# A change to a kernel

A Trainium2 kernel in raw Bass. Each change is traced through the code before it is run; then its result is given, and at the end why.

## The inputs

From the reference program:

~~~python
kernel_name = 'mk_flamingo_gated_d1_seqx_r8_214b67'
~~~

The reference program's inputs, by name, type and shape:

~~~text
x: float32 [32, 64, 256]
ctx_2048: float32 [32, 64, 256]
g_xattn: float32 [1]
g_ffn: float32 [1]
L0_xattn_Wq: float32 [512, 64]
L0_xattn_Wkv: float32 [1024, 64]
L0_xattn_Wout: float32 [64, 512]
L0_xattn_bout: float32 [64]
L0_ffn_gate_w: float32 [8, 256]
L0_ffn_w1: float32 [8, 128, 256]
L0_ffn_w2: float32 [8, 256, 128]
L0_ffn_w3: float32 [8, 128, 256]
L0_ffn_ws1: float32 [128, 256]
L0_ffn_ws2: float32 [256, 128]
L0_ffn_ws3: float32 [128, 256]
~~~

## The kernel

This version passes the check below. Parts that the changes do not touch are left out, as marked.

~~~python
from contextlib import ExitStack
import numpy as np
import concourse.bass as bass
from concourse import mybir
F32 = mybir.dt.float32
F32R = mybir.dt.float32r
ALU = mybir.AluOpType
ACT = mybir.ActivationFunctionType
AX = mybir.AxisListType
P = 128
B, C, N = 32, 64, 256
HEADS, DH = 8, 64
E_ROUTED, INTER = 8, 128
EXPERTS = E_ROUTED + 1
D = N
PAIRS = B // 2
JB = N // P
DB = D // P
EPS = 1e-5
CHUNK = 512
TILES = CHUNK // P
CHUNKS = B * C // CHUNK
W_COLS = EXPERTS * (2 * DB * INTER + D)
W_STEP = W_COLS // B
RING = ["G0", "G1", "U0", "G2", "G3", "S0", "S1", "S2", "S3", "U1", "S4", "S5", "S6", "S7"]
RN = len(RING)
K_ID, K_HEAD, K_PAIR, K_FOLD, K_DEN, K_RANK = 0, 128, 136, 648, 712, 776
K_COLS = 784
def constants():
    k = np.zeros((P, K_COLS), np.float32)
    k[:, K_ID:K_ID + P] = np.eye(P)
    for h in range(HEADS):
        k[C + h, K_HEAD + h] = 1
        row = 32 * (h % 4) + h // 4
        at = K_PAIR + P * (h // 2) + C * (h % 2)
        k[row, at:at + C] = 1
    k[:, K_FOLD:K_FOLD + C] = np.vstack([np.eye(C), np.eye(C)])
    k[:, K_DEN:K_DEN + 32] = 1
    k[:, K_DEN + 1] = 0
    k[:, K_DEN + 32 + 1] = 1
    k[:, K_RANK:K_RANK + E_ROUTED] = E_ROUTED - np.arange(E_ROUTED)
    return k
def need(eng, sem, value):
    if not isinstance(value, int) or value > 0:
        eng.wait_ge(sem, value)
def build(nc, x, ctx_in, g_xattn, g_ffn, wq, wk, wv, woT, bout, gateT, w_all, consts, out):
    with ExitStack() as stack:
        def sb(name, shape, dt=F32):
            return stack.enter_context(nc.sbuf_tensor(name, shape, dt))
        def bank(name):
            return stack.enter_context(nc.psum_tensor(name, [P, 512], F32))
        def sem(name):
            return stack.enter_context(nc.semaphore(name))
        kst = sb("kst", [P, K_COLS])
        ident_r = sb("ident_r", [P, P], F32R)
        pair_r = sb("pair_r", [P, HEADS // 2, P], F32R)
        mhl = sb("mhl", [P, HEADS, P], F32R)
        nhl = sb("nhl", [P, HEADS, C], F32R)
        gates = sb("gates", [P, 2])
        tg = sb("tg", [P, 2])
# ... lines 61 to 70 left out
        x1 = sb("x1", [P, PAIRS, D])
# ... lines 72 to 82 left out
        def attn_sb(name, shape, dt=F32):
            return attention.enter_context(nc.sbuf_tensor(name, shape, dt))
# ... lines 85 to 99 left out
        ex = [attn_sb(f"ex{h}", [P, JB, N]) for h in range(HEADS)]
        wq2, wk2, wv2 = (ex[h].rearrange("p b (k c) -> p (b k) c", c=2 * C).rearrange("p k (r c) -> p k r c", r=2) for h in range(3))
        wo = ex[3][:, 0, :].rearrange("p (k c) -> p k c", c=C)
        os_ = [attn_sb(f"os{q}", [P, HEADS // 2, N]) for q in range(2)]
        rz = attn_sb("rz", [P, N])
        rzh = attn_sb("rzh", [P, N], F32R)
        rzl = attn_sb("rzl", [P, N], F32R)
        acc = attn_sb("acc", [P, N])
        xr = attn_sb("xr", [P, N])
        ps = [bank("ps0"), bank("ps1")]
        pt = [bank("pt0"), bank("pt1")]
        po = [bank("po0"), bank("po1")]
        pz, pm = bank("pz"), bank("pm")
        setup_in = sem("setup_in")
        small_in = sem("small_in")
        w_in = [sem(f"w_in{q}") for q in range(2)]
        consts_done = sem("consts_done")
# ... lines 117 to 141 left out
        mt_done = sem("mt_done")
        st_done = sem("st_done")
        exp_done = sem("exp_done")
        av_done = sem("av_done")
        z_done = sem("z_done")
        os_done = sem("os_done")
        recip_done = sem("recip_done")
        rzh_done = sem("rzh_done")
        rzl_done = sem("rzl_done")
        rb_done = sem("rb_done")
        mul_done = sem("mul_done")
        add_done = sem("add_done")
        sum_done = sem("sum_done")
        y_done = sem("y_done")
        xr_done = sem("xr_done")
        res_done = sem("res_done")
        bnt_done = sem("bnt_done")
# ... lines 159 to 167 left out
        lg_done = sem("lg_done")
# ... lines 169 to 182 left out
        def body_loop(eng, step, finish):
            step(0, 0)
            step(0, 1)
            with eng.Fori(1, PAIRS - 1) as it:
                step(it, 0)
                step(it, 1)
            step(PAIRS - 1, 0)
            step(PAIRS - 1, 1)
            finish()
        def known(v, limit):
            return not isinstance(v, int) or v < limit
        block = attention.enter_context(nc.Block())
        @block.sync
        def _(sp):
            def load(b, q, b_after):
                need(sp, xn_done, b_after)
                for r in (0, C):
                    sp.dma_start(raw_x[q][r:r + C, :], x[bass.ds(b, 1), :, :].rearrange("o c n -> (o c) n")).then_inc(x_in[q], 16)
                need(sp, cl_done, b_after)
                for r in (0, C):
                    sp.dma_start(raw_c[q][r:r + C, :], ctx_in[bass.ds(b, 1), :, :].rearrange("o c n -> (o c) n")).then_inc(c_in[q], 16)
            for t, w in ((wq2, wq), (wk2, wk), (wv2, wv)):
                for r in range(2):
                    sp.dma_start(t[:, :, r, :], w.rearrange("(k p) c -> p k c", p=P)).then_inc(setup_in, 16)
            sp.dma_start(wo[:, :, :], woT.rearrange("(k p) c -> p k c", p=P)).then_inc(setup_in, 16)
            sp.dma_start(kst[:, :], consts).then_inc(setup_in, 16)
            load(0, 0, 0)
            load(1, 1, 0)
            for t, g in enumerate((g_xattn, g_ffn)):
                sp.dma_start(gates[:, t:t + 1], g.rearrange("(a o) -> a o", a=1).broadcast_to([P, 1])).then_inc(small_in, 16)
            for r in (0, C):
                sp.dma_start(bo[r:r + C, :], bout.rearrange("(c o) -> c o", o=1)).then_inc(small_in, 16)
            sp.dma_start(gate_t[:, :, :], gateT.rearrange("(k p) e -> p k e", p=P)).then_inc(small_in, 16)
            def step(it, p):
                s = 2 * it + p
                need(sp, wl_done, s - 1)
                sp.dma_start(w_raw[p][:, :], w_all[:, bass.ds(s * W_STEP, W_STEP)]).then_inc(w_in[p], 16)
                if known(s + 2, B):
                    load(s + 2, p, s + 1)
                if p == 0:
                    need(sp, res_done, 2 * it)
                    sp.dma_start(xr[:, :], x[bass.ds(2 * it, 2), :, :].rearrange("b c n -> (b c) n")).then_inc(xr_in, 16)
            body_loop(sp, step, lambda: None)
        @block.tensor
        def _(pe):
            pe.wait_ge(setup_in, 16 * 8)
            for h in range(HEADS):
                r, k = DH * (h % 2), h // 2
                pe.matmul(ps[h % 2][:, P * k:P * k + P], wk2[r:r + DH, k, :, :].rearrange("d r c -> d (r c)"),
                          wq2[r:r + DH, k, :, :].rearrange("d r c -> d (r c)"), start=True, stop=True)
            for h in range(HEADS):
                r, k = DH * (h % 2), h // 2
                mm = pe.matmul(pt[h % 2][:, C * k:C * k + C], wv2[r:r + DH, k, :, :].rearrange("d r c -> d (r c)"),
                               wo[r:r + DH, k, :], start=True, stop=True)
            mm.then_inc(mprod_done, 1)
            pe.wait_ge(mhl_done, 4)
            pe.wait_ge(consts_done, 3)
# ... lines 240 to 268 left out
            def max_rows(b, free_sem, free_at):
                need(pe, max_done, 8 * b + 8)
                need(pe, free_sem, free_at)
                for ib in range(JB):
                    mm = pe.matmul(pm[:, P * ib:P * ib + P], nmax[:, ib, :], ident_r[:, :], start=True, stop=True)
                mm.then_inc(mt_filled, 1)
            def scores(s, p, h):
                if h == 0:
                    need(pe, xl_done, s + 1)
                    need(pe, mt_done, s + 1)
                    need(pe, gs_done, 4 * s + 4)
                need(pe, exp_done, 8 * s + h - 1)
                for jb in range(JB):
                    js = slice(P * jb, P * jb + P)
                    pe.matmul(pt[h % 2][:, N * jb:N * jb + N], ghl[p][:, h, js], xh[p][:, :], start=True, stop=False)
                    mm = pe.matmul(pt[h % 2][:, N * jb:N * jb + N], ghs[p][:, h, js], xlm[p][:, :], start=False, stop=True)
                mm.then_inc(st_done, 1)
            def weighted(s, p, k):
                need(pe, exp_done, 8 * s + 2 * k + 2)
                need(pe, u_done, 2 * s + 2)
                need(pe, os_done, 4 * s + k - 1)
                for jb in range(JB):
                    for r in range(2):
                        h = 2 * k + r
                        mm = pe.matmul(po[k % 2][C * r:C * r + C, 0:N], u[p][:, jb, h, :], ex[h][:, jb, :],
                                       start=(jb == 0), stop=(jb == JB - 1))
                mm.then_inc(av_done, 1)
            def denominators(s, k):
                if k == 0:
                    need(pe, recip_done, s)
                for jb in range(JB):
                    for t in range(4):
                        mm = pe.matmul(pz[32 * t:32 * t + 32, 0:N], kst[:, K_DEN + 32 * k:K_DEN + 32 * k + 32],
                                       ex[4 * k + t][:, jb, :], start=(k == 0 and jb == 0), stop=(k == 1 and jb == JB - 1))
                mm.then_inc(z_done, 1)
            def spread(f, k):
                if k == 0:
                    need(pe, rzl_done, f + 1)
                    need(pe, mt_done, f + 2 if known(f + 1, B) else B)
                else:
                    need(pe, mul_done, 2 * f + 1)
                for r in range(2):
                    o = pm[:, N * r:N * r + N]
                    pe.matmul(o, pair_r[:, 2 * k + r, :], rzh[:, :], start=True, stop=False)
                    mm = pe.matmul(o, pair_r[:, 2 * k + r, :], rzl[:, :], start=False, stop=True)
                mm.then_inc(rb_done, 1)
            def fold(f, fp):
                need(pe, sum_done, f + 1)
                need(pe, mul_done, 2 * f + 2)
                pe.matmul(pm[C * fp:C * fp + C, 0:N], kst[:, K_FOLD:K_FOLD + C], acc[:, :], start=True, stop=True).then_inc(y_done, 1)
            def turn(pair, f):
                need(pe, xn2_done, pair + 1)
                need(pe, res_done, f + 1)
                for db in range(DB):
                    mm = pe.transpose(pm[:, P * db:P * db + P], xn2[:, P * db:P * db + P], kst[:, K_ID:K_ID + P])
                mm.then_inc(tr_done, 1)
            def route(pair):
                need(pe, xt_done, pair + 1)
                for db in range(DB):
                    mm = pe.matmul(pm[:, 0:E_ROUTED], xt[:, db, :], gate_t[:, db, :], start=(db == 0), stop=(db == DB - 1))
                mm.then_inc(lg_filled, 1)
            for use in RING:
                ring(use, 0, 0)
            max_rows(0, mhl_done, 0)
            def step(it, p):
# ... lines 334 to 338 left out
                def r(*uses):
                    if nxt:
                        for use in uses:
                            ring(use, n, q)
                scores(s, p, 0)
                r("G0")
                scores(s, p, 1)
                r("G1", "U0")
                scores(s, p, 2)
                r("G2")
                if fin:
                    spread(f, 0)
                scores(s, p, 3)
                r("G3")
                weighted(s, p, 0)
                if fin:
                    spread(f, 1)
                r("S0")
                scores(s, p, 4)
                r("S1")
                scores(s, p, 5)
                r("S2")
                weighted(s, p, 1)
                denominators(s, 0)
                r("S3", "U1")
                scores(s, p, 6)
                if fin:
                    fold(f, q)
                r("S4")
                scores(s, p, 7)
                r("S5")
                if tok:
                    turn(it - 1, f)
                weighted(s, p, 2)
                r("S6", "S7")
                if tok:
                    route(it - 1)
                weighted(s, p, 3)
                if nxt:
                    if tok:
                        max_rows(n, lg_done, it)
                    else:
                        max_rows(n, res_done, s)
                denominators(s, 1)
            def finish():
                spread(B - 1, 0)
                spread(B - 1, 1)
                fold(B - 1, 1)
                turn(PAIRS - 1, B - 1)
                route(PAIRS - 1)
            body_loop(pe, step, finish)
        @block.scalar
        def _(act):
            act.wait_ge(mprod_done, 1)
            for r in range(2):
                act.activation(mhl[:, r:HEADS:2, :], ps[r][:, :].rearrange("p (k c) -> p k c", c=P), ACT.Copy).then_inc(mhi_done, 1)
            for r in range(2):
                act.activation(nhl[:, r:HEADS:2, :], pt[r][:, 0:4 * C].rearrange("p (k c) -> p k c", c=C), ACT.Copy).then_inc(mhi_done, 1)
            act.wait_ge(small_in, 16 * 5)
            act.activation(tg[:, :], gates[:, :], ACT.Tanh).then_inc(tanh_done, 1)
            def g_high(b, q, i):
                need(act, ring_filled, RN * b + RING.index(f"G{i}") + 1)
                src = ps[RING.index(f"G{i}") % 2]
                act.activation(ghl[q][:, 2 * i:2 * i + 2, :].rearrange("p h j -> p (h j)"), src[:, :], ACT.Copy).then_inc(gh_done, 1)
                act.activation(ghs[q][0:C, 2 * i:2 * i + 2, :].rearrange("p h j -> p (h j)"), src[0:C, :], ACT.Copy).then_inc(gs_done, 1)
            def u_out(b, q, i):
                need(act, ring_filled, RN * b + RING.index(f"U{i}") + 1)
                act.activation(u[q][:, i, :, :].rearrange("p h c -> p (h c)"), ps[RING.index(f"U{i}") % 2][:, :], ACT.Copy).then_inc(u_done, 1)
            def expo(s, h):
                need(act, st_done, 8 * s + h + 1)
                need(act, z_done, 2 * s - 1 + h // 4)
                act.activation(ex[h][:, :, :].rearrange("p b i -> p (b i)"), pt[h % 2][:, :], ACT.Exp).then_inc(exp_done, 1)
            def sums_out(s, p, k):
                need(act, av_done, 4 * s + k + 1)
                if k == 0:
                    need(act, sum_done, s - 1)
                act.activation(os_[p][:, k, :], po[k % 2][:, 0:N], ACT.Copy).then_inc(os_done, 1)
            def rz_high(f):
                need(act, recip_done, f + 1)
                need(act, rb_done, 2 * f)
                act.activation(rzh[:, :], rz[:, :], ACT.Copy).then_inc(rzh_done, 1)
            def turned(pair):
                need(act, tr_done, pair + 1)
                need(act, lg_filled, pair)
                need(act, xtl_done, pair)
                act.activation(xt[:, :, :].rearrange("p b t -> p (b t)"), pm[:, 0:D], ACT.Copy).then_inc(xt_done, 1)
                need(act, xt_done, pair + 1)
                act.activation(xth[:, :, bass.ds(P * pair, P)], xt[:, :, :], ACT.Copy).then_inc(xth_done, 1)
            for i, use in enumerate(RING):
                if use[0] == "G":
# ... lines 429 to 431 left out
            def step(it, p):
                s, q = 2 * it + p, 1 - p
                n, f = s + 1, s - 1
                nxt = known(n, B)
                fin = not isinstance(s, int) or s > 0
                tok = p == 1 and (not isinstance(it, int) or it > 0)
                expo(s, 0)
                if nxt:
                    g_high(n, q, 0)
                expo(s, 1)
                if nxt:
                    g_high(n, q, 1)
                if fin:
                    rz_high(f)
                if nxt:
                    u_out(n, q, 0)
                expo(s, 2)
                if nxt:
                    g_high(n, q, 2)
                expo(s, 3)
                if nxt:
                    g_high(n, q, 3)
                sums_out(s, p, 0)
                expo(s, 4)
                expo(s, 5)
                sums_out(s, p, 1)
                if nxt:
                    u_out(n, q, 1)
                expo(s, 6)
                expo(s, 7)
                if tok:
                    turned(it - 1)
                sums_out(s, p, 2)
                sums_out(s, p, 3)
            def finish():
                rz_high(B - 1)
                turned(PAIRS - 1)
            body_loop(act, step, finish)
        @block.vector
        def _(dve):
            dve.memset(nmax[:, :, :].bitcast(F32), 0.0).then_inc(zero_done, 1)
            for q in range(2):
                dve.memset(xlm[q][C:P, :].bitcast(F32), 0.0).then_inc(zero_done, 1)
            dve.wait_ge(setup_in, 16 * 8)
            dve.tensor_scalar(ident_r[:, :], kst[:, K_ID:K_ID + P], 1.0, None, ALU.mult).then_inc(consts_done, 1)
            dve.tensor_scalar(pair_r[:, :, :].rearrange("p k m -> p (k m)"), kst[:, K_PAIR:K_PAIR + 4 * P], 1.0, None, ALU.mult).then_inc(consts_done, 1)
            def stats(b, q, i):
                need(dve, x_in[q], 32 * i)
                dve.bn_stats(bn6[q][:, :], raw_x[q][:, :]).then_inc(bn_done, 1)
            def aggregate(b, q):
                dve.bn_aggr(mv[q][:, :], bn6[q][:, :]).then_inc(stats_done, 1)
            def norm(b, q):
                need(dve, rstd_done, b + 1)
                need(dve, st_done, 8 * (b - 1))
                dve.tensor_scalar(xh[q][:, :], raw_x[q][:, :], mv[q][:, 0:1], rstd[q][:, 0:1], ALU.subtract, ALU.mult).then_inc(xh_done, 1)
                need(dve, xl_done, b)
                dve.tensor_scalar(xn[:, :], raw_x[q][0:C, :], mv[q][0:C, 0:1], rstd[q][0:C, 0:1], ALU.subtract, ALU.mult).then_inc(xn_done, 1)
# ... lines 489 to 504 left out
            def g_low(b, q, i):
                need(dve, gh_done, 4 * b + i + 1)
                lo = ghl[q][C:P, 2 * i:2 * i + 2, :].rearrange("p h j -> p (h j)")
                dve.tensor_tensor(lo, ps[RING.index(f"G{i}") % 2][C:P, :], lo.bitcast(F32), ALU.subtract).then_inc(gl_done, 1)
            def maxima(b, h):
                k = RING.index(f"S{h}")
                need(dve, ring_filled, RN * b + k + 1)
                dve.tensor_reduce(nmax[:, :, C + h], ps[k % 2][:, :].rearrange("p (b j) -> p b j", j=N), AX.X, ALU.max, negate=True).then_inc(max_done, 1)
            def max_in(b, q):
                need(dve, mt_filled, b + 1)
                dve.tensor_copy(xlm[q][C:C + HEADS, :], pm[C:C + HEADS, 0:N]).then_inc(mt_done, 1)
            def recip(f):
                need(dve, z_done, 2 * f + 2)
                need(dve, rzl_done, f)
                dve.reciprocal(rz[:, :], pz[:, 0:N]).then_inc(recip_done, 1)
            def divide(f, fp, k):
                need(dve, rb_done, 2 * f + k + 1)
                need(dve, os_done, 4 * f + 2 * k + 2)
                o = os_[fp][:, 2 * k:2 * k + 2, :].rearrange("p k i -> p (k i)")
                dve.tensor_tensor(o, o, pm[:, :], ALU.mult).then_inc(mul_done, 1)
            def residual(f, fp, pair):
                need(dve, y_done, f + 1)
                need(dve, xr_done, pair + 1)
                rows = slice(C * fp, C * fp + C)
                dve.scalar_tensor_tensor(out=x1[rows, pair, :] if isinstance(pair, int) else x1[rows, bass.ds(pair, 1), :].rearrange("p o d -> p (o d)"),
                                         in0=pm[rows, 0:N], scalar=tg[rows, 0:1], in1=xr[rows, :], op0=ALU.mult, op1=ALU.add).then_inc(res_done, 1)
            def x1_of(pair):
                return x1[:, bass.ds(pair, 1), :].rearrange("p o d -> p (o d)")
            def token_stats(pair):
                need(dve, res_done, 2 * pair + 2)
                dve.bn_stats(bn6t[:, :], x1_of(pair)).then_inc(bnt_done, 1)
            def token_aggregate():
                dve.bn_aggr(mvt[:, :], bn6t[:, :]).then_inc(statt_done, 1)
            def token_norm(pair):
                need(dve, rstdt_done, pair + 1)
                need(dve, tr_done, pair)
                dve.tensor_scalar(xn2[:, :], x1_of(pair), mvt[:, 0:1], rstdt[:, 0:1], ALU.subtract, ALU.mult).then_inc(xn2_done, 1)
            def logits_out(pair):
                need(dve, lg_filled, pair + 1)
                dve.tensor_copy(logit[:, bass.ds(pair, 1), :].rearrange("p o e -> p (o e)"), pm[:, 0:E_ROUTED]).then_inc(lg_done, 1)
            def weights_high(s, it, p):
                cols = bass.ds(s * W_STEP, W_STEP)
                need(dve, w_in[p], 16 * (it + 1))
                dve.tensor_scalar(w_hi[:, cols], w_raw[p][:, :], 1.0, None, ALU.mult).then_inc(wh_done, 1)
# ... lines 549 to 554 left out
            def step(it, p):
                s, q = 2 * it + p, 1 - p
                n, f = s + 1, s - 1
                nxt = known(n, B)
                fin = not isinstance(s, int) or s > 0
                late = not isinstance(it, int) or it > 0
                if nxt:
                    norm(n, q)
                if p == 1 and late:
                    token_norm(it - 1)
                if fin:
                    recip(f)
                if nxt:
                    for i in range(3):
                        g_low(n, q, i)
                if fin:
                    divide(f, q, 0)
                if nxt:
                    g_low(n, q, 3)
                if fin:
                    divide(f, q, 1)
                weights_high(s, it, p)
                if nxt:
                    for h in range(4):
                        maxima(n, h)
                if fin:
                    residual(f, q, it if p == 1 else it - 1)
                if p == 0 and late:
                    token_stats(it - 1)
                if known(s + 2, B):
                    stats(s + 2, p, it + 2)
                if nxt:
                    maxima(n, 4)
                if p == 0 and late:
                    need(dve, bnt_done, it)
                if known(s + 2, B):
                    need(dve, bn_done, s + 3)
                if nxt:
                    maxima(n, 5)
                if p == 0 and late:
                    token_aggregate()
                if known(s + 2, B):
                    aggregate(s + 2, p)
                if nxt:
                    for h in range(6, 8):
                        maxima(n, h)
                if p == 1 and late:
                    logits_out(it - 1)
                if nxt:
                    max_in(n, q)
            def finish():
                recip(B - 1)
                divide(B - 1, 1, 0)
                divide(B - 1, 1, 1)
                residual(B - 1, 1, PAIRS - 1)
                token_stats(PAIRS - 1)
                need(dve, bnt_done, PAIRS)
                token_aggregate()
                token_norm(PAIRS - 1)
                logits_out(PAIRS - 1)
            body_loop(dve, step, finish)
        @block.gpsimd
        def _(pool):
# ... lines 618 to 620 left out
            def rstd_of(b, q):
                need(pool, stats_done, b + 1)
                need(pool, xn_done, b - 1)
                pool.tensor_tensor(ve[q][:, :], mv[q][:, 1:2], eps[:, :], ALU.add).then_inc(ve_done, 1)
                need(pool, ve_done, b + 1)
                pool.tensor_tensor(rstd[q][:, :], ve[q][:, :], minus_half[:, :], ALU.pow).then_inc(rstd_done, 1)
            def split_context(b, q, i):
                need(pool, c_in[q], 32 * i)
                need(pool, ring_filled, RN * (b - 2) + RING.index("U1") + 1)
                pool.tensor_tensor(ch[q][:, :], raw_c[q][:, :], zero[:, :].broadcast_to([P, N]), ALU.add).then_inc(ch_done, 1)
                need(pool, ch_done, b + 1)
                pool.tensor_tensor(cl[q][:, :], raw_c[q][:, :], ch[q][:, :].bitcast(F32), ALU.subtract).then_inc(cl_done, 1)
            def x_low(b, q):
                need(pool, xn_done, b + 1)
                need(pool, st_done, 8 * (b - 1))
                pool.tensor_tensor(xlm[q][0:C, :], xn[:, :], xh[q][0:C, :].bitcast(F32), ALU.subtract).then_inc(xl_done, 1)
            pool.wait_ge(zero_done, 6)
            split_context(0, 0, 1)
            rstd_of(0, 0)
            rstd_of(1, 1)
            x_low(0, 0)
            split_context(1, 1, 1)
            pool.wait_ge(tg_done, 1)
            def rz_low(f):
                need(pool, rzh_done, f + 1)
                pool.tensor_tensor(rzl[:, :], rz[:, :], rzh[:, :].bitcast(F32), ALU.subtract).then_inc(rzl_done, 1)
            def add_heads(f, fp):
                need(pool, mul_done, 2 * f + 2)
                o = os_[fp]
                pool.tensor_tensor(o[:, 0:2, :].rearrange("p k i -> p (k i)"), o[:, 0:2, :].rearrange("p k i -> p (k i)"),
                                   o[:, 2:4, :].rearrange("p k i -> p (k i)"), ALU.add).then_inc(add_done, 1)
                need(pool, add_done, f + 1)
                need(pool, y_done, f)
                pool.tensor_tensor(acc[:, :], o[:, 0, :], o[:, 1, :], ALU.add).then_inc(sum_done, 1)
            def weights_low(s, p):
                cols = bass.ds(s * W_STEP, W_STEP)
                need(pool, wh_done, s + 1)
                pool.tensor_tensor(w_lo[:, cols], w_raw[p][:, :], w_hi[:, cols].bitcast(F32), ALU.subtract).then_inc(wl_done, 1)
            def residual_x(it):
                need(pool, xr_in, 16 * (it + 1))
                pool.tensor_tensor(xr[:, :], xr[:, :], tgb[:, :].broadcast_to([P, N]), ALU.add).then_inc(xr_done, 1)
            def token_rstd(pair):
                need(pool, statt_done, pair + 1)
                pool.tensor_tensor(vet[:, :], mvt[:, 1:2], eps[:, :], ALU.add).then_inc(vet_done, 1)
                need(pool, vet_done, pair + 1)
                need(pool, xn2_done, pair)
                pool.tensor_tensor(rstdt[:, :], vet[:, :], minus_half[:, :], ALU.pow).then_inc(rstdt_done, 1)
            def token_low(pair):
                cols = bass.ds(P * pair, P)
                need(pool, xth_done, pair + 1)
                pool.tensor_tensor(xtl[:, :, cols], xt[:, :, :], xth[:, :, cols].bitcast(F32), ALU.subtract).then_inc(xtl_done, 1)
            def step(it, p):
                s, q = 2 * it + p, 1 - p
                n, f = s + 1, s - 1
                fin = not isinstance(s, int) or s > 0
                late = not isinstance(it, int) or it > 0
                if known(n, B):
                    x_low(n, q)
                if p == 1:
                    residual_x(it)
                if fin:
                    rz_low(f)
                    add_heads(f, q)
                weights_low(s, p)
                if known(s + 2, B):
                    split_context(s + 2, p, it + 2)
                if p == 0 and late:
                    token_rstd(it - 1)
                if known(s + 2, B):
                    rstd_of(s + 2, p)
                if p == 1 and late:
                    token_low(it - 1)
            def finish():
                rz_low(B - 1)
                add_heads(B - 1, 1)
                token_rstd(PAIRS - 1)
                token_low(PAIRS - 1)
            body_loop(pool, step, finish)
        attention.close()
        experts = stack.enter_context(ExitStack())
        def ffn_sb(name, shape, dt=F32):
            return experts.enter_context(nc.sbuf_tensor(name, shape, dt))
# ... lines 703 to 708 left out
        hs = [ffn_sb(f"hs{q}", [P, CHUNK]) for q in range(2)]
# ... lines 710 to 712 left out
        UNITS = 2 * EXPERTS
        LAG = 2
# ... lines 715 to 719 left out
        def _(sp):
            o_rows = out.rearrange("b c n -> (b c) n")
            with sp.Fori(0, CHUNKS // 2) as it:
                for half in range(2):
                    sp.wait_ge(y2_done, 2 * (UNITS * it + EXPERTS * (half + 1)))
                    for t in range(TILES):
                        tile = (2 * it + half) * TILES + t
                        sp.dma_start(o_rows[bass.ds(tile * P, P), :], x1[:, bass.ds(tile, 1), :].rearrange("p o d -> p (o d)")).then_inc(out_done, 16)
            sp.wait_ge(out_done, 16 * PAIRS)
# ... lines 729 to 764 left out
        def _(act):
            act.wait_ge(rt_done, 2)
            act.activation(score[:, :, :], left[:, :, :], ACT.Exp).then_inc(rexp_done, 1)
            with act.Fori(0, CHUNKS // 2) as it:
                for j in range(UNITS + 1):
                    if j < UNITS:
                        k = UNITS * it + j
                        act.wait_ge(hu_filled, k + 1)
                        if j >= 2:
                            act.wait_ge(hs_done, k - 1)
                        act.activation(th[j % 2][:, :], ps[j % 2][:, :], ACT.Tanh, scale=0.5).then_inc(th_done, 1)
                    if j >= 1:
                        k, r = UNITS * it + j - 1, (j - 1) % 3
                        act.wait_ge(g_done, k + 1)
                        if j - 1 >= 3:
                            act.wait_ge(y2_filled, 2 * (k - 2))
                        act.activation(gh[r][:, :], g[r][:, :], ACT.Copy).then_inc(ghi_done, 1)
# ... lines 782 to 784 left out
            def small(ins):
                ins.then_inc(rt_done, 1)
                n[0] += 1
                dve.wait_ge(rt_done, n[0])
# ... lines 789 to 833 left out
        def _(pool):
            with pool.Fori(0, CHUNKS // 2) as it:
                for j in range(UNITS):
                    k, r = UNITS * it + j, j % 3
                    pool.wait_ge(ghi_done, k + 1)
                    if j >= 3:
                        pool.wait_ge(y2_filled, 2 * (k - 2))
                    pool.tensor_tensor(gl[r][:, :], g[r][:, :], gh[r][:, :].bitcast(F32), ALU.subtract).then_inc(glo_done, 1)
def kernel(**inputs):
    from concourse import bacc
    from concourse.bass_utils import run_bass_kernel_spmd
    def get(name):
        return np.ascontiguousarray(inputs[name])
# ... lines 847 to 859 left out
    args = [nc.dram_tensor(k, a.shape, mybir.dt.from_np(a.dtype), kind="ExternalInput").ap() for k, a in arrays.items()]
    out = nc.dram_tensor("out", (B, C, N), F32, kind="ExternalOutput").ap()
# ... lines 862 to 865 left out
~~~

## The check

Each version is built for the chip and then run in the instruction-level simulator with its race detector on. The run must end, and the outputs must be finite and agree with the reference within bounds. A version can fail by a data race, a semaphore race, a deadlock, NaN or inf, wrong values, a read of memory that it has not written, or a refusal by the build. The simulator fills memory that was never written with NaN and refuses most reads of bytes that still belong to an earlier tile. The race detector takes semaphore waits and drains, with what follows from them, as order. Queue order serves between TensorE's matmuls and transposes, except in the row-tile case below; on another engine it does not order a compute instruction's write after an earlier compute instruction's read, whatever the distance. It also counts as data races, when nothing orders them, two engines on one PSUM bank and 32-partition quadrant, reads included; two matmuls from different row tiles of one tiling mode into one bank and quadrant; and two Pool instructions in which different Q7 cores both read or both write the same 16 partitions, the cores being counted from each operand's start partition. A wait on an engine's compute instruction covers its earlier compute instructions. Most reads of SBUF or PSUM bytes last written under another tensor's name are refused, padding included.

## Change 1, to the kernel above

~~~diff
--- before.py
+++ after.py
@@ -22,10 +22,11 @@
 CHUNKS = B * C // CHUNK
 W_COLS = EXPERTS * (2 * DB * INTER + D)
 W_STEP = W_COLS // B
-RING = ["G0", "G1", "U0", "G2", "G3", "S0", "S1", "S2", "S3", "U1", "S4", "S5", "S6", "S7"]
+RING = ["G0", "G1", "G2", "S0", "G3", "S1", "S2", "S3", "S4", "S5", "S6", "U0", "S7", "U1"]
 RN = len(RING)
-K_ID, K_HEAD, K_PAIR, K_FOLD, K_DEN, K_RANK = 0, 128, 136, 648, 712, 776
-K_COLS = 784
+K_ID, K_HEAD, K_FOLD, K_DEN, K_RANK, K_LOW, K_PAIR = 0, 128, 136, 200, 264, 272, 273
+K_KEPT = K_PAIR
+K_COLS = K_PAIR + HEADS // 2 * P
 def constants():
     k = np.zeros((P, K_COLS), np.float32)
     k[:, K_ID:K_ID + P] = np.eye(P)
@@ -33,11 +34,14 @@
         k[C + h, K_HEAD + h] = 1
         row = 32 * (h % 4) + h // 4
         at = K_PAIR + P * (h // 2) + C * (h % 2)
-        k[row, at:at + C] = 1
+        k[row, at:at + C] = k[row + 2, at:at + C] = 1
     k[:, K_FOLD:K_FOLD + C] = np.vstack([np.eye(C), np.eye(C)])
     k[:, K_DEN:K_DEN + 32] = 1
-    k[:, K_DEN + 1] = 0
-    k[:, K_DEN + 32 + 1] = 1
+    for row in (1, 3):
+        k[:, K_DEN + row] = 0
+        k[:, K_DEN + 32 + row] = 1
+    for t in range(4):
+        k[32 * t + 2:32 * t + 4, K_LOW] = -1
     k[:, K_RANK:K_RANK + E_ROUTED] = E_ROUTED - np.arange(E_ROUTED)
     return k
 def need(eng, sem, value):
@@ -51,7 +55,7 @@
             return stack.enter_context(nc.psum_tensor(name, [P, 512], F32))
         def sem(name):
             return stack.enter_context(nc.semaphore(name))
-        kst = sb("kst", [P, K_COLS])
+        kst = sb("kst", [P, K_KEPT])
         ident_r = sb("ident_r", [P, P], F32R)
         pair_r = sb("pair_r", [P, HEADS // 2, P], F32R)
         mhl = sb("mhl", [P, HEADS, P], F32R)
@@ -100,11 +104,13 @@
         ex = [attn_sb(f"ex{h}", [P, JB, N]) for h in range(HEADS)]
         wq2, wk2, wv2 = (ex[h].rearrange("p b (k c) -> p (b k) c", c=2 * C).rearrange("p k (r c) -> p k r c", r=2) for h in range(3))
         wo = ex[3][:, 0, :].rearrange("p (k c) -> p k c", c=C)
+        k_pair = ex[4].rearrange("p b i -> p (b i)")
+        ez = [attn_sb(f"ez{t}", [P, N]) for t in range(4)]
         os_ = [attn_sb(f"os{q}", [P, HEADS // 2, N]) for q in range(2)]
         rz = attn_sb("rz", [P, N])
         rzh = attn_sb("rzh", [P, N], F32R)
-        rzl = attn_sb("rzl", [P, N], F32R)
-        acc = attn_sb("acc", [P, N])
+        rzc = attn_sb("rzc", [P, N], F32R)
+        acc = [attn_sb(f"acc{q}", [P, N]) for q in range(2)]
         xr = attn_sb("xr", [P, N])
         ps = [bank("ps0"), bank("ps1")]
         pt = [bank("pt0"), bank("pt1")]
@@ -147,7 +153,8 @@
         os_done = sem("os_done")
         recip_done = sem("recip_done")
         rzh_done = sem("rzh_done")
-        rzl_done = sem("rzl_done")
+        rzc_done = sem("rzc_done")
+        ez_done = sem("ez_done")
         rb_done = sem("rb_done")
         mul_done = sem("mul_done")
         add_done = sem("add_done")
@@ -205,7 +212,8 @@
                 for r in range(2):
                     sp.dma_start(t[:, :, r, :], w.rearrange("(k p) c -> p k c", p=P)).then_inc(setup_in, 16)
             sp.dma_start(wo[:, :, :], woT.rearrange("(k p) c -> p k c", p=P)).then_inc(setup_in, 16)
-            sp.dma_start(kst[:, :], consts).then_inc(setup_in, 16)
+            sp.dma_start(kst[:, :], consts[:, 0:K_KEPT]).then_inc(setup_in, 16)
+            sp.dma_start(k_pair, consts[:, K_PAIR:K_COLS]).then_inc(setup_in, 16)
             load(0, 0, 0)
             load(1, 1, 0)
             for t, g in enumerate((g_xattn, g_ffn)):
@@ -219,13 +227,13 @@
                 sp.dma_start(w_raw[p][:, :], w_all[:, bass.ds(s * W_STEP, W_STEP)]).then_inc(w_in[p], 16)
                 if known(s + 2, B):
                     load(s + 2, p, s + 1)
-                if p == 0:
-                    need(sp, res_done, 2 * it)
+                if p == 1:
+                    need(sp, res_done, it)
                     sp.dma_start(xr[:, :], x[bass.ds(2 * it, 2), :, :].rearrange("b c n -> (b c) n")).then_inc(xr_in, 16)
             body_loop(sp, step, lambda: None)
         @block.tensor
         def _(pe):
-            pe.wait_ge(setup_in, 16 * 8)
+            pe.wait_ge(setup_in, 16 * 9)
             for h in range(HEADS):
                 r, k = DH * (h % 2), h // 2
                 pe.matmul(ps[h % 2][:, P * k:P * k + P], wk2[r:r + DH, k, :, :].rearrange("d r c -> d (r c)"),
@@ -294,31 +302,28 @@
                                        start=(jb == 0), stop=(jb == JB - 1))
                 mm.then_inc(av_done, 1)
             def denominators(s, k):
+                need(pe, ez_done, 8 * s + 4 * k + 4)
                 if k == 0:
                     need(pe, recip_done, s)
-                for jb in range(JB):
-                    for t in range(4):
-                        mm = pe.matmul(pz[32 * t:32 * t + 32, 0:N], kst[:, K_DEN + 32 * k:K_DEN + 32 * k + 32],
-                                       ex[4 * k + t][:, jb, :], start=(k == 0 and jb == 0), stop=(k == 1 and jb == JB - 1))
+                for t in range(4):
+                    mm = pe.matmul(pz[32 * t:32 * t + 32, 0:N], kst[:, K_DEN + 32 * k:K_DEN + 32 * k + 32],
+                                   ez[t][:, :], start=(k == 0), stop=(k == 1))
                 mm.then_inc(z_done, 1)
-            def spread(f, k):
-                if k == 0:
-                    need(pe, rzl_done, f + 1)
-                    need(pe, mt_done, f + 2 if known(f + 1, B) else B)
-                else:
-                    need(pe, mul_done, 2 * f + 1)
+            def spread(f, k, free_sem, free_at):
+                need(pe, rzc_done, f + 1)
+                need(pe, free_sem, free_at)
                 for r in range(2):
-                    o = pm[:, N * r:N * r + N]
-                    pe.matmul(o, pair_r[:, 2 * k + r, :], rzh[:, :], start=True, stop=False)
-                    mm = pe.matmul(o, pair_r[:, 2 * k + r, :], rzl[:, :], start=False, stop=True)
+                    mm = pe.matmul(pm[:, N * r:N * r + N], pair_r[:, 2 * k + r, :], rzc[:, :], start=True, stop=True)
                 mm.then_inc(rb_done, 1)
-            def fold(f, fp):
-                need(pe, sum_done, f + 1)
-                need(pe, mul_done, 2 * f + 2)
-                pe.matmul(pm[C * fp:C * fp + C, 0:N], kst[:, K_FOLD:K_FOLD + C], acc[:, :], start=True, stop=True).then_inc(y_done, 1)
-            def turn(pair, f):
+            def fold(pair, free_sem, free_at):
+                need(pe, sum_done, 2 * pair + 2)
+                need(pe, free_sem, free_at)
+                for r in range(2):
+                    mm = pe.matmul(pm[C * r:C * r + C, 0:N], kst[:, K_FOLD:K_FOLD + C], acc[r][:, :], start=True, stop=True)
+                mm.then_inc(y_done, 1)
+            def turn(pair, free_sem, free_at):
                 need(pe, xn2_done, pair + 1)
-                need(pe, res_done, f + 1)
+                need(pe, free_sem, free_at)
                 for db in range(DB):
                     mm = pe.transpose(pm[:, P * db:P * db + P], xn2[:, P * db:P * db + P], kst[:, K_ID:K_ID + P])
                 mm.then_inc(tr_done, 1)
@@ -340,51 +345,57 @@
                     if nxt:
                         for use in uses:
                             ring(use, n, q)
+                if fin:
+                    weighted(f, q, 2)
                 scores(s, p, 0)
                 r("G0")
                 scores(s, p, 1)
-                r("G1", "U0")
+                r("G1")
+                if fin:
+                    weighted(f, q, 3)
+                if tok:
+                    fold(it - 1, mt_done, s + 1)
                 scores(s, p, 2)
                 r("G2")
                 if fin:
-                    spread(f, 0)
+                    denominators(f, 1)
                 scores(s, p, 3)
-                r("G3")
+                r("S0", "G3")
                 weighted(s, p, 0)
-                if fin:
-                    spread(f, 1)
-                r("S0")
+                r("S1")
                 scores(s, p, 4)
-                r("S1")
+                r("S2")
                 scores(s, p, 5)
-                r("S2")
+                r("S3")
+                if fin:
+                    spread(f, 0, *((res_done, it) if tok else (mt_done, s + 1)))
+                r("S4")
                 weighted(s, p, 1)
+                if fin:
+                    spread(f, 1, mul_done, 2 * f + 1)
                 denominators(s, 0)
-                r("S3", "U1")
                 scores(s, p, 6)
-                if fin:
-                    fold(f, q)
-                r("S4")
+                r("S5")
                 scores(s, p, 7)
-                r("S5")
-                if tok:
-                    turn(it - 1, f)
-                weighted(s, p, 2)
-                r("S6", "S7")
+                r("S6", "U0")
+                if tok:
+                    turn(it - 1, mul_done, 2 * f + 2)
+                r("S7", "U1")
                 if tok:
                     route(it - 1)
-                weighted(s, p, 3)
                 if nxt:
                     if tok:
                         max_rows(n, lg_done, it)
                     else:
-                        max_rows(n, res_done, s)
-                denominators(s, 1)
+                        max_rows(n, mul_done, 2 * f + 2)
             def finish():
-                spread(B - 1, 0)
-                spread(B - 1, 1)
-                fold(B - 1, 1)
-                turn(PAIRS - 1, B - 1)
+                weighted(B - 1, 1, 2)
+                weighted(B - 1, 1, 3)
+                denominators(B - 1, 1)
+                spread(B - 1, 0, lg_done, PAIRS - 1)
+                spread(B - 1, 1, mul_done, 2 * B - 1)
+                fold(PAIRS - 1, mul_done, 2 * B)
+                turn(PAIRS - 1, res_done, PAIRS)
                 route(PAIRS - 1)
             body_loop(pe, step, finish)
         @block.scalar
@@ -406,7 +417,8 @@
                 act.activation(u[q][:, i, :, :].rearrange("p h c -> p (h c)"), ps[RING.index(f"U{i}") % 2][:, :], ACT.Copy).then_inc(u_done, 1)
             def expo(s, h):
                 need(act, st_done, 8 * s + h + 1)
-                need(act, z_done, 2 * s - 1 + h // 4)
+                need(act, av_done, 4 * (s - 1) + h // 2 + 1)
+                need(act, ez_done, 8 * (s - 1) + h + 1)
                 act.activation(ex[h][:, :, :].rearrange("p b i -> p (b i)"), pt[h % 2][:, :], ACT.Exp).then_inc(exp_done, 1)
             def sums_out(s, p, k):
                 need(act, av_done, 4 * s + k + 1)
@@ -415,7 +427,7 @@
                 act.activation(os_[p][:, k, :], po[k % 2][:, 0:N], ACT.Copy).then_inc(os_done, 1)
             def rz_high(f):
                 need(act, recip_done, f + 1)
-                need(act, rb_done, 2 * f)
+                need(act, rzc_done, f)
                 act.activation(rzh[:, :], rz[:, :], ACT.Copy).then_inc(rzh_done, 1)
             def turned(pair):
                 need(act, tr_done, pair + 1)
@@ -435,35 +447,38 @@
                 nxt = known(n, B)
                 fin = not isinstance(s, int) or s > 0
                 tok = p == 1 and (not isinstance(it, int) or it > 0)
+                def g_(i):
+                    if nxt:
+                        g_high(n, q, i)
+                if fin:
+                    sums_out(f, q, 2)
                 expo(s, 0)
-                if nxt:
-                    g_high(n, q, 0)
+                g_(0)
                 expo(s, 1)
-                if nxt:
-                    g_high(n, q, 1)
+                g_(1)
+                if fin:
+                    sums_out(f, q, 3)
+                expo(s, 2)
+                g_(2)
+                expo(s, 3)
+                g_(3)
                 if fin:
                     rz_high(f)
-                if nxt:
-                    u_out(n, q, 0)
-                expo(s, 2)
-                if nxt:
-                    g_high(n, q, 2)
-                expo(s, 3)
-                if nxt:
-                    g_high(n, q, 3)
                 sums_out(s, p, 0)
                 expo(s, 4)
                 expo(s, 5)
                 sums_out(s, p, 1)
+                expo(s, 6)
+                expo(s, 7)
+                if nxt:
+                    u_out(n, q, 0)
+                if tok:
+                    turned(it - 1)
                 if nxt:
                     u_out(n, q, 1)
-                expo(s, 6)
-                expo(s, 7)
-                if tok:
-                    turned(it - 1)
-                sums_out(s, p, 2)
-                sums_out(s, p, 3)
             def finish():
+                sums_out(B - 1, 1, 2)
+                sums_out(B - 1, 1, 3)
                 rz_high(B - 1)
                 turned(PAIRS - 1)
             body_loop(act, step, finish)
@@ -472,9 +487,9 @@
             dve.memset(nmax[:, :, :].bitcast(F32), 0.0).then_inc(zero_done, 1)
             for q in range(2):
                 dve.memset(xlm[q][C:P, :].bitcast(F32), 0.0).then_inc(zero_done, 1)
-            dve.wait_ge(setup_in, 16 * 8)
+            dve.wait_ge(setup_in, 16 * 9)
             dve.tensor_scalar(ident_r[:, :], kst[:, K_ID:K_ID + P], 1.0, None, ALU.mult).then_inc(consts_done, 1)
-            dve.tensor_scalar(pair_r[:, :, :].rearrange("p k m -> p (k m)"), kst[:, K_PAIR:K_PAIR + 4 * P], 1.0, None, ALU.mult).then_inc(consts_done, 1)
+            dve.tensor_scalar(pair_r[:, :, :].rearrange("p k m -> p (k m)"), k_pair, 1.0, None, ALU.mult).then_inc(consts_done, 1)
             def stats(b, q, i):
                 need(dve, x_in[q], 32 * i)
                 dve.bn_stats(bn6[q][:, :], raw_x[q][:, :]).then_inc(bn_done, 1)
@@ -515,23 +530,26 @@
                 dve.tensor_copy(xlm[q][C:C + HEADS, :], pm[C:C + HEADS, 0:N]).then_inc(mt_done, 1)
             def recip(f):
                 need(dve, z_done, 2 * f + 2)
-                need(dve, rzl_done, f)
+                need(dve, rzc_done, f)
                 dve.reciprocal(rz[:, :], pz[:, 0:N]).then_inc(recip_done, 1)
+            def rz_split(f):
+                need(dve, rzh_done, f + 1)
+                need(dve, rb_done, 2 * f)
+                dve.scalar_tensor_tensor(out=rzc[:, :], in0=rzh[:, :].bitcast(F32), scalar=kst[:, K_LOW:K_LOW + 1], in1=rz[:, :],
+                                         op0=ALU.mult, op1=ALU.add).then_inc(rzc_done, 1)
             def divide(f, fp, k):
                 need(dve, rb_done, 2 * f + k + 1)
                 need(dve, os_done, 4 * f + 2 * k + 2)
                 o = os_[fp][:, 2 * k:2 * k + 2, :].rearrange("p k i -> p (k i)")
                 dve.tensor_tensor(o, o, pm[:, :], ALU.mult).then_inc(mul_done, 1)
-            def residual(f, fp, pair):
-                need(dve, y_done, f + 1)
+            def residual(pair):
+                need(dve, y_done, pair + 1)
                 need(dve, xr_done, pair + 1)
-                rows = slice(C * fp, C * fp + C)
-                dve.scalar_tensor_tensor(out=x1[rows, pair, :] if isinstance(pair, int) else x1[rows, bass.ds(pair, 1), :].rearrange("p o d -> p (o d)"),
-                                         in0=pm[rows, 0:N], scalar=tg[rows, 0:1], in1=xr[rows, :], op0=ALU.mult, op1=ALU.add).then_inc(res_done, 1)
+                dve.scalar_tensor_tensor(out=x1_of(pair), in0=pm[:, 0:N], scalar=tg[:, 0:1], in1=xr[:, :],
+                                         op0=ALU.mult, op1=ALU.add).then_inc(res_done, 1)
             def x1_of(pair):
                 return x1[:, bass.ds(pair, 1), :].rearrange("p o d -> p (o d)")
             def token_stats(pair):
-                need(dve, res_done, 2 * pair + 2)
                 dve.bn_stats(bn6t[:, :], x1_of(pair)).then_inc(bnt_done, 1)
             def token_aggregate():
                 dve.bn_aggr(mvt[:, :], bn6t[:, :]).then_inc(statt_done, 1)
@@ -558,55 +576,62 @@
                 nxt = known(n, B)
                 fin = not isinstance(s, int) or s > 0
                 late = not isinstance(it, int) or it > 0
+                tok = p == 1 and late
+                def m(*hs):
+                    if nxt:
+                        for h in hs:
+                            maxima(n, h)
                 if nxt:
                     norm(n, q)
-                if p == 1 and late:
-                    token_norm(it - 1)
+                    g_low(n, q, 0)
+                    g_low(n, q, 1)
+                if tok:
+                    residual(it - 1)
+                    need(dve, res_done, it)
+                if nxt:
+                    g_low(n, q, 2)
+                if tok:
+                    token_stats(it - 1)
+                    need(dve, bnt_done, it)
+                m(0)
+                if tok:
+                    token_aggregate()
                 if fin:
                     recip(f)
                 if nxt:
-                    for i in range(3):
-                        g_low(n, q, i)
-                if fin:
-                    divide(f, q, 0)
-                if nxt:
                     g_low(n, q, 3)
-                if fin:
-                    divide(f, q, 1)
-                weights_high(s, it, p)
-                if nxt:
-                    for h in range(4):
-                        maxima(n, h)
-                if fin:
-                    residual(f, q, it if p == 1 else it - 1)
-                if p == 0 and late:
-                    token_stats(it - 1)
+                m(1)
+                if fin:
+                    rz_split(f)
+                m(2)
                 if known(s + 2, B):
                     stats(s + 2, p, it + 2)
-                if nxt:
-                    maxima(n, 4)
-                if p == 0 and late:
-                    need(dve, bnt_done, it)
+                m(3)
+                if fin:
+                    divide(f, q, 0)
                 if known(s + 2, B):
                     need(dve, bn_done, s + 3)
-                if nxt:
-                    maxima(n, 5)
-                if p == 0 and late:
-                    token_aggregate()
+                m(4)
                 if known(s + 2, B):
                     aggregate(s + 2, p)
-                if nxt:
-                    for h in range(6, 8):
-                        maxima(n, h)
-                if p == 1 and late:
+                if fin:
+                    divide(f, q, 1)
+                if tok:
+                    token_norm(it - 1)
+                m(5)
+                weights_high(s, it, p)
+                m(6, 7)
+                if tok:
                     logits_out(it - 1)
                 if nxt:
                     max_in(n, q)
             def finish():
                 recip(B - 1)
+                rz_split(B - 1)
                 divide(B - 1, 1, 0)
                 divide(B - 1, 1, 1)
-                residual(B - 1, 1, PAIRS - 1)
+                residual(PAIRS - 1)
+                need(dve, res_done, PAIRS)
                 token_stats(PAIRS - 1)
                 need(dve, bnt_done, PAIRS)
                 token_aggregate()
@@ -641,17 +666,19 @@
             x_low(0, 0)
             split_context(1, 1, 1)
             pool.wait_ge(tg_done, 1)
-            def rz_low(f):
-                need(pool, rzh_done, f + 1)
-                pool.tensor_tensor(rzl[:, :], rz[:, :], rzh[:, :].bitcast(F32), ALU.subtract).then_inc(rzl_done, 1)
-            def add_heads(f, fp):
+            def add_keys(s, h):
+                need(pool, exp_done, 8 * s + h + 1)
+                if h % 4 == 0:
+                    need(pool, z_done, 2 * s + h // 4)
+                pool.tensor_tensor(ez[h % 4][:, :], ex[h][:, 0, :], ex[h][:, 1, :], ALU.add).then_inc(ez_done, 1)
+            def add_heads(f, fp, folded):
                 need(pool, mul_done, 2 * f + 2)
                 o = os_[fp]
                 pool.tensor_tensor(o[:, 0:2, :].rearrange("p k i -> p (k i)"), o[:, 0:2, :].rearrange("p k i -> p (k i)"),
                                    o[:, 2:4, :].rearrange("p k i -> p (k i)"), ALU.add).then_inc(add_done, 1)
                 need(pool, add_done, f + 1)
-                need(pool, y_done, f)
-                pool.tensor_tensor(acc[:, :], o[:, 0, :], o[:, 1, :], ALU.add).then_inc(sum_done, 1)
+                need(pool, y_done, folded)
+                pool.tensor_tensor(acc[fp][:, :], o[:, 0, :], o[:, 1, :], ALU.add).then_inc(sum_done, 1)
             def weights_low(s, p):
                 cols = bass.ds(s * W_STEP, W_STEP)
                 need(pool, wh_done, s + 1)
@@ -674,25 +701,36 @@
                 n, f = s + 1, s - 1
                 fin = not isinstance(s, int) or s > 0
                 late = not isinstance(it, int) or it > 0
+                tok = p == 1 and late
+                if fin:
+                    for h in range(6, 8):
+                        add_keys(f, h)
                 if known(n, B):
                     x_low(n, q)
-                if p == 1:
-                    residual_x(it)
-                if fin:
-                    rz_low(f)
-                    add_heads(f, q)
-                weights_low(s, p)
+                add_keys(s, 0)
+                if p == 0 and late:
+                    residual_x(it - 1)
+                add_keys(s, 1)
                 if known(s + 2, B):
                     split_context(s + 2, p, it + 2)
-                if p == 0 and late:
+                if tok:
                     token_rstd(it - 1)
+                add_keys(s, 2)
+                weights_low(s, p)
+                add_keys(s, 3)
+                if fin:
+                    add_heads(f, q, it if p == 1 else it - 1)
                 if known(s + 2, B):
                     rstd_of(s + 2, p)
-                if p == 1 and late:
+                for h in range(4, 6):
+                    add_keys(s, h)
+                if tok:
                     token_low(it - 1)
             def finish():
-                rz_low(B - 1)
-                add_heads(B - 1, 1)
+                for h in range(6, 8):
+                    add_keys(B - 1, h)
+                residual_x(PAIRS - 1)
+                add_heads(B - 1, 1, PAIRS - 1)
                 token_rstd(PAIRS - 1)
                 token_low(PAIRS - 1)
             body_loop(pool, step, finish)
~~~

### Trace

1. Hunks in order.
 - RING: G3 falls to slot 4, U0 to 11, U1 to 13.
 - Constants: K_PAIR moves last (273 to 784); rows 2 and 3 join the K_DEN pattern; a K_LOW column appears; `kst` keeps 273 columns.
 - Buffers: `k_pair` is a view of `ex[4]`; `ez` (4 × [P, N]), `rzc` and two `acc` are added; semaphores `rzc_done` and `ez_done` are new.
 - SP: one more setup DMA; the xr load moves to p == 1 behind `res_done, it`.
 - PE: setup wait becomes 16 * 9; `denominators` reads `ez`; `spread`, `fold` and `turn` take their pm-free wait as arguments; `step` and `finish` are reordered, with the last two `weighted` and the second `denominators` a step late.
 - ACT: `expo` waits on `av_done` and `ez_done`; `rz_high` on `rzc_done`; order changed.
 - DVE: `rz_split` added, `residual` is per pair, order changed, `weights_high` after `m(5)`.
 - Pool: `add_keys` replaces `rz_low`; `add_heads` picks `acc[fp]`; order changed, `weights_low` between `add_keys(s, 2)` and `add_keys(s, 3)`.

2. Constants arithmetic. For k = 0, pz rows 32t+1 and 32t+3 get zero and the rest head t; for k = 1, rows 1 and 3 get head 4+t. `rzc = rzh*K_LOW + rz` gives rz, rounded on write, on rows 0 and 1, and rz - rzh on rows 2 and 3. `k[row, ...] = k[row + 2, ...] = 1` adds high and low in one matmul. Sound.

3. `k_pair` storage: is `ex[4]` overwritten before DVE has read it? DVE waits `setup_in, 16 * 9`, reads `k_pair`, and increments `consts_done`; PE waits `consts_done, 3` before any ring or score matmul, so `expo(0, 4)` behind `st_done` 5 comes later. The bytes carry the same tensor's name. Closed, provided the unprinted third increment adds no surplus.

4. `ex` reuse: `expo(s, h)` waits `av_done, 4 * (s - 1) + h // 2 + 1` and `ez_done, 8 * (s - 1) + h + 1`. These cover both readers, `weighted` and `add_keys`. At s = 1, h = 6 they are 4 and 7, matching weighted(0, 3) and add_keys(0, 6).

5. `ez` reuse: `need(pool, z_done, 2 * s + h // 4)` at h = 0 asks for 2s, the second denominators of s-1; at h = 4 for 2s+1, the first of s. The following three adds stand behind the same wait. pz is freed by `need(pe, recip_done, s)`.

6. pm chain, s = 3 (it = 1, p = 1): fold(0) behind `mt_done` 4; residual gives `res_done` 1; spread(2, 0) waits that; spread(2, 1) waits `mul_done` 5; turn waits `mul_done` 6; route waits `xt_done`; max_rows waits `lg_done` 1. Each writer follows the previous reader. At s = 0 the argument is `mul_done, 0`, no wait, and pm's last reader was max_in(0), which scores(0) awaited through `mt_done` 1. Ordered.

7. `acc` and xr. add_heads(2it) waits `y_done, it`, which is fold(it-1), the last reader of acc[0]; add_heads(2it-1) waits it-1. The xr load waits `res_done, it`, the residual that last read xr; `residual_x(it - 1)` runs at the next p == 0. The finish with PAIRS - 1 = 15 agrees: `xr_in` 256, `y_done` 15.

8. Operands of `rz_split` are all SBUF starting at partition 0; `residual` has one PSUM input, pm, within the Trainium skill's limit of one PSUM tensor input per VectorE instruction.

9. Cross-engine progress in step s = 0, where fin and tok are false (n = 1). PE order: scores 0, G0, scores 1, G1, scores 2, G2, scores 3, S0, G3, weighted(0, 0), S1, scores 4, S2, scores 5, S3, S4, weighted(0, 1), denominators(0, 0), scores 6, S5. So S5 stands behind denominators(0, 0).

10. What does denominators(0, 0) need? `need(pe, ez_done, 8 * s + 4 * k + 4)` is `ez_done` ≥ 4. Only `add_keys` increments it, once per head, so `add_keys(0, 3)` must have run. Pool order: x_low(1), add_keys 0, add_keys 1, split_context(2), add_keys 2, `weights_low(s, p)`, add_keys 3.

11. What does weights_low(0, 0) need? `need(pool, wh_done, s + 1)` is `wh_done` ≥ 1. The only printed increment is in `weights_high`. Its DVE call stands as `m(5)`, `weights_high(s, it, p)`, `m(6, 7)`. Before it comes `maxima(1, 5)`, with `need(dve, ring_filled, RN * b + k + 1)`: k = RING.index("S5") = 9, so 14 + 10 = 24.

12. Could `ring_filled` reach 24 without S5? The prologue fills RN = 14 uses, and G0, G1, G2, S0, G3, S1, S2, S3, S4 are nine more: 23. The tenth is S5, issued on PE after denominators(0, 0). The inside of `ring` is left out, but one fill per use is what every `RING.index(...) + 1` wait relies on.

13. The cycle: PE at denominators(0, 0) waits for Pool's add_keys(0, 3); Pool waits at weights_low(0) for DVE's weights_high(0); DVE waits at maxima(1, 5) for S5; S5 is queued behind denominators(0, 0). Could a queue step over a waiting instruction? The Trainium skill describes TensorE's reordering as the pull-ahead of LDWEIGHTS only, with matmuls in program order, and the VectorE and GpSimd queues as FIFO. None can pass.

14. Could an unseen part of the DVE prologue raise `wh_done` earlier? The call `weights_high(s, it, p)` is made once in each of the 32 steps with its own w_cols slice and `w_in` count. A prologue call is not visible, and nothing in the printed order suggests one. In the earlier code weights_high ran before `maxima(n, 0)`, and denominators did not depend on Pool's adds, so no such ring existed.

15. Remaining places, briefly. ACT after expo 5 and sums_out waits on the stalled PE and cannot help. The other Pool waits between adds, such as `token_rstd` on `statt_done`, precede S5 by way of `m(0)` and would resolve. `add_heads` after add_keys 3 does not feed the first four.

16. Ranking: no race or bad read was found in the printed lines before the stall. The three-engine cycle is met in the very first step and does not depend on timing. The forecast is a deadlock, with the unprinted `ring` and prologue lines as the remaining uncertainty.

Verdict before the run: it deadlocks (chance of passing: 4 in 100).

### Result

The version deadlocked.

~~~text
DeadlockException: Deadlock detected!
simulate(): machine quiescent with 41 timeline(s) still parked — deadlock:
  core 0 I-1403: parked on SemWait { wait: SyncWait { sync_type: semaphore, id: 133, ant_name: Some("st_done"), wait_mode: sem_ge_imm, wait_value: Some(7), wait_reg: None }, receive_overhead_ns: 8 }
  core 0 I-1933: parked on SemWait { wait: SyncWait { sync_type: semaphore, id: 125, ant_name: Some("ring_filled"), wait_mode: sem_ge_imm, wait_value: Some(24), wait_reg: None }, receive_overhead_ns: 7 }
[cut]
~~~

## Trying a fix

Step 13 of the trace has the cycle. In the message, I-1933 waits `ring_filled` 24, the count for S5 in `maxima(1, 5)`; I-1403 waits `st_done` 7, which is `expo(0, 6)` behind PE's stalled `scores`. The rest is cut. `add_keys(s, 3)` must precede `weights_low(s, p)`.

~~~diff
--- before.py
+++ after.py
@@ -717,6 +717,6 @@
                     token_rstd(it - 1)
                 add_keys(s, 2)
+                add_keys(s, 3)
                 weights_low(s, p)
-                add_keys(s, 3)
                 if fin:
                     add_heads(f, q, it if p == 1 else it - 1)
~~~

The fourth `ez_done` no longer depends on `wh_done`, so denominators(0, 0) can run and S5 can follow. `weights_low` then waits for work that needs no later Pool instruction of its step, and every count stays the same. Later printed waits were followed round a full step without another cycle. The left-out `ring` waits, and a race or wrong value that the stall hid, remain the risk. Chance of passing: 86 in 100.

The patched version passed the check.

The run confirms that the moved `weights_low` breaks the circle; it was not run on a chip. The patch cures the fault and adds no wait. Issuing `weights_high` ahead of `m(5)` on VectorE would be another place to mend. The `ring` waits stay unprinted, so the pass supports them without showing them.

## Why change 1 failed

The deciding rule is in the code: waits in in-order queues form a circle. The Trainium skill gives VectorE and GpSimd strict FIFO queues and lets TensorE pull only LDWEIGHTS ahead, so a chip would hang too (not run). In the earlier kernel `weights_high` preceded every `maxima` of the step, and `denominators` did not wait for Pool's key sums.

The trace in hindsight. The forecast before the first run was right, and steps 9 to 13 decided it.

Step 1 is false in "G3 falls to slot 4": G3 was already at index 4 of the old `RING` and stays there; U0 goes from 2 to 11 and U1 from 9 to 13. Nothing later uses the slip.

Step 12 rested on the left-out `ring`, and step 14 supposed that no unseen prologue raises `wh_done`. The parked `ring_filled` wait and the patched version, which only moves `weights_low`, support both. Step 3 left open the unprinted `consts_done` increment; the patched version keeps the setup lines as they are and so supports the step.

To carry over. When an instruction gains a wait on another engine's work, follow everything queued ahead of that work on that engine and on the engines it waits for. If any of it needs an increment that only an instruction queued behind the new wait can give, the kernel hangs at the first step in which all those waits occur.
